# A change to a kernel

A Trainium2 kernel in raw Bass. Each change is traced through the code before it is run; then its result is given, and at the end why.

## The inputs

The reference program's inputs, by name, type and shape:

~~~text
x: float32 [8, 256, 128]
ctx_768: float32 [8, 256, 96]
L0_xattn_W_Q: float32 [128, 128]
L0_xattn_W_K: float32 [96, 128]
L0_xattn_W_V: float32 [96, 128]
L0_xattn_W_O: float32 [128, 128]
L0_xattn_ln_lat_g: float32 [128]
L0_xattn_ln_lat_b: float32 [128]
L0_xattn_ln_in_g: float32 [96]
L0_xattn_ln_in_b: float32 [96]
L0_ffn_W_r: float32 [128, 128]
L0_ffn_W_k: float32 [128, 128]
L0_ffn_W_v: float32 [128, 128]
L0_ffn_mu_r: float32 [128]
L0_ffn_mu_k: float32 [128]
L1_xattn_Wq: float32 [128, 128]
L1_xattn_bq: float32 [128]
L1_xattn_Wk: float32 [96, 128]
L1_xattn_bk: float32 [128]
L1_xattn_Wv: float32 [96, 128]
L1_xattn_bv: float32 [128]
L1_xattn_W1: float32 [128, 256]
L1_xattn_b1: float32 [256]
L1_xattn_W2: float32 [256, 128]
L1_xattn_b2: float32 [128]
L1_ffn_router_w: float32 [8, 128]
L1_ffn_w_gate: float32 [8, 256, 128]
L1_ffn_w_up: float32 [8, 256, 128]
L1_ffn_w_down: float32 [8, 128, 256]
L2_xattn_Wq: float32 [128, 128]
L2_xattn_bq: float32 [128]
L2_xattn_Wk: float32 [96, 128]
L2_xattn_bk: float32 [128]
L2_xattn_Wv: float32 [96, 128]
L2_xattn_bv: float32 [128]
L2_xattn_Wo: float32 [128, 128]
L2_xattn_bo: float32 [128]
L2_ffn_ln_g: float32 [128]
L2_ffn_ln_b: float32 [128]
L2_ffn_rW: float32 [128, 8]
L2_ffn_rb: float32 [8]
L2_ffn_W1: float32 [8, 128, 256]
L2_ffn_b1: float32 [8, 256]
L2_ffn_W2: float32 [8, 256, 128]
L2_ffn_b2: float32 [8, 128]
L3_xattn_ln1_g: float32 [128]
L3_xattn_ln1_b: float32 [128]
L3_xattn_ln2_g: float32 [96]
L3_xattn_ln2_b: float32 [96]
L3_xattn_Wq: float32 [128, 128]
L3_xattn_bq: float32 [128]
L3_xattn_Wk: float32 [96, 128]
L3_xattn_bk: float32 [128]
L3_xattn_Wv: float32 [96, 128]
L3_xattn_bv: float32 [128]
L3_xattn_Wo: float32 [128, 128]
L3_xattn_bo: float32 [128]
L3_ffn_gate_w: float32 [8, 128]
L3_ffn_w1: float32 [8, 128, 128]
L3_ffn_w2: float32 [8, 128, 128]
L3_ffn_w3: float32 [8, 128, 128]
L3_ffn_w1s: float32 [1, 128, 128]
L3_ffn_w2s: float32 [1, 128, 128]
L3_ffn_w3s: float32 [1, 128, 128]
~~~

## The kernel

This version passes the check below. Parts that the changes do not touch are left out, as marked.

~~~python
from contextlib import ExitStack
import concourse.bass as bass
from concourse import mybir
import numpy as np
F32 = mybir.dt.float32
BF16 = mybir.dt.bfloat16
F16 = mybir.dt.float16
ALU = mybir.AluOpType
ACT = mybir.ActivationFunctionType
AX = mybir.AxisListType.X
P = 128
B = 8
T = 256
D = 128
C = 96
NT = B * T // P
EPS = 1e-5
NBLK = 4
BLK = B * T // NBLK
BT = BLK // P
E = 8
# ... lines 22 to 29 left out
PACKS = {
# ... lines 31 to 37 left out
    "moe2": [("router", 8), ("rb", 8), ("xg", 1), ("xb", 1), ("w1", 2048), ("b1", 16), ("w2", 2048), ("b2", 128)],
    "att3": [("wq", 128), ("wk", 128), ("wv", 128), ("bq", 1), ("bk", 1), ("bv", 128), ("wo", 128), ("bo", 128),
             ("xg", 1), ("xb", 1), ("cg", 1), ("cb", 1)],
    "moe3": [("router", 8), ("w1", 9 * 128), ("w3", 9 * 128), ("w2", 9 * 128)],
}
STAGES = [s for s in PACKS if s != "consts"]
ATT = ("att0", "att1", "att2")
FLOWS = {"att0": ("att0", "att1"), "att2": ("att2",)}
MOE = ("moe1", "moe2", "moe3")
# ... lines 47 to 52 left out
PER_BATCH = {s: (1, 8) for s in ATT}
PER_MIX = {"ffn0": (1, 8)}
ALL_ATT = {s: (1, 8) for s in (*ATT, "att3")}
# ... lines 56 to 62 stand in the diff
    "var_ready": {**PER_BATCH, **NORM_GROUPS},
    "rstd_ready": {**PER_BATCH, **NORM_GROUPS},
    "z_ready": {**PER_BATCH, **{s: (4, 1) for s in AT_ONCE}},
    "zt_psum": {**PER_BATCH, **{s: (4, 1) for s in AT_ONCE}, "att3": (8, 1)},
    "zt_ready": {**PER_BATCH, **{s: (4, 1) for s in AT_ONCE}, "att3": (8, 1)},
    "x_plus": {"moe2": (2, 1)},
    "x_updated": {**ALL_ATT, "moe1": (8, 4), "moe2": (8, 4), "moe3": (1, 4)},
# ... lines 70 to 77 left out
    "xb_ready": {s: (1, 8) for s in ("att1", "att2", "att3")},
    "qk0_ready": PER_BATCH, "qkrest_ready": PER_BATCH, "qk1_ready": PER_BATCH, "qk2_ready": PER_BATCH,
    "v0_ready": PER_BATCH, "vrest_ready": PER_BATCH, "v1_ready": PER_BATCH, "v2_ready": PER_BATCH,
    "rows_psum": {s: (H[s], 8) for s in ATT},
    "max_done": {s: (H[s], 8) for s in ATT},
    "max_split": {s: (3, 8) for s in ATT},
# ... lines 84 to 86 left out
    "cols_psum": {s: (H[s], 8) for s in ATT},
    "exp_ready": {s: (H[s], 8) for s in ATT},
    "low_by_dve": {s: (len(LOW_BY_DVE[s]), 8) for s in ATT},
    "low_by_pool": {s: (H[s] - len(LOW_BY_DVE[s]), 8) for s in ATT},
    "sums_done": {s: (H[s], 8) for s in ATT},
# ... lines 92 to 156 left out
def build(nc, args, out):
    counts = Counts()
    done = counts.done
    with ExitStack() as ctx:
        def sb(name, shape, dt=F32):
            return ctx.enter_context(nc.sbuf_tensor(name, shape, dt))
        sem = {name: ctx.enter_context(nc.semaphore(name)) for name in EVENTS}
# ... lines 164 to 172 left out
        x_sb = sb("x_sb", [P, NT, D])
# ... lines 174 to 190 left out
        stats = sb("stats", [P, NT, 6])
# ... lines 192 to 241 left out
        TURN, SIDE = 4, 7
# ... lines 243 to 258 left out
        def head_number(s, a, u):
            return B * sum(H[t] for t in ATT[:ATT.index(s)]) + a * H[s] + u
# ... lines 261 to 266 left out
        def buf(s, b):
            return (B * ATT.index(s) + b) % 3
        def steps_of(flow):
            stages = FLOWS[flow]
            last = B * len(stages)
            def at(g):
                if g < 0:
                    return stages[0], g
                return (stages[g // B], g % B) if g < last else (stages[-1], B + g - last)
# ... lines 276 to 280 left out
            return [b if flow == "att0" and valid(b) else None for b in (g - 4, g - 5, g - 6)]
# ... lines 282 to 288 stand in the diff
            return 0 <= b < B
        def wait(eng, name, stage, b, k=None):
            value = done(name, stage, b, k)
            if isinstance(value, int) and value <= 0:
                return
            eng.wait_ge(sem[name], value)
        def before(stage):
            names = [s for s in STAGES if s != "ffn0"]
            return names[names.index(stage) - 1] if names.index(stage) else None
        def after(stage):
            return STAGES[STAGES.index(stage) + 1]
        def wait_x(eng, stage):
            prev = before(stage)
            if prev:
                eng.wait_ge(sem["x_updated"], done("x_updated", prev, 99))
        def uses(s, b):
            return [st for st in ATT for i in range(B)
                    if buf(st, i) == buf(s, b) and (ATT.index(st), i) <= (ATT.index(s), b)]
# ... lines 307 to 312 left out
        def _(sp):
            xin = args["x"].rearrange("(n p) d -> p n d", p=P)
            cin = args["ctx"].rearrange("(n p) d -> p n d", p=P)
            sp.dma_start(x_sb[:, 0:2, :], xin[:, 0:2, :]).then_inc(loaded["x0"], 16)
# ... lines 317 to 319 left out
            sp.dma_start(x_sb[:, 2:, :], xin[:, 2:, :]).then_inc(loaded["x"], 16)
# ... lines 321 to 324 left out
            for s in ("moe1", "att2", "att3"):
                sp.dma_start(pack[s][:, 0:cols[s]], args[s]).then_inc(loaded[s], 16)
            for flow in FLOWS:
                if flow == "att2":
                    sp.wait_ge(sem["x_updated"], done("x_updated", "moe1", 99))
                    sp.dma_start(pack["moe2"][:, 0:cols["moe2"]], args["moe2"]).then_inc(loaded["moe2"], 16)
# ... lines 331 to 351 left out
            sp.wait_ge(sem["x_updated"], done("x_updated", "moe2", 99))
            sp.dma_start(pack["moe3"][:, 0:cols["moe3"]], args["moe3"]).then_inc(loaded["moe3"], 16)
            def spread(first, last):
                at = slice(first * BLK, (last + 1) * BLK)
                wait(sp, "wt_ready", "moe3", 0, last)
# ... lines 357 to 359 left out
            def store(blk):
                wait(sp, "x_updated", "moe3", blk)
                sp.dma_start(out.rearrange("(n p) d -> p n d", p=P)[:, blk * BT:(blk + 1) * BT, :],
                             x_sb[:, blk * BT:(blk + 1) * BT, :]).then_inc(stored, 16)
            for blk in range(NBLK):
# ... lines 365 to 368 left out
                for e in range(E):
                    n = blk * E + e
                    if n >= 2:
                        wait(sp, "zs_ready", "moe3", (n - 2) // E, (n - 2) % E)
# ... lines 373 to 376 left out
            store(NBLK - 1)
            sp.wait_ge(stored, 16 * NBLK)
        @block.vector
        def _(dve):
# ... lines 381 to 385 left out
            def take_stats(s, n, context):
# ... lines 387 to 394 left out
                for t in range(2):
                    last = dve.bn_stats(stats[:, t, :], x_sb[:, 2 * n + t, :])
                if context:
                    for t in range(2):
                        last = dve.bn_stats(stats[:, 2 + t, :], ctx_sb[:, 2 * n + t, :])
                last.then_inc(sem["stats_taken"], 1)
                wait(dve, "stats_taken", s, n)
                for t in range(4 if context else 2):
                    last = dve.bn_aggr(moments[:, t, :], stats[:, t, :])
                last.then_inc(sem["moments_ready"], 1)
            def apply_norm(s, n, context):
                wait(dve, "rstd_ready", s, n)
                wait(dve, "moments_ready", s, n)
                wait(dve, "zt_psum", s, n - 1)
                for t in range(2):
                    last = dve.tensor_scalar(z[:, t, :], x_sb[:, 2 * n + t, :], moments[:, t, 0:1], rstd[:, 0, t:t + 1],
                                             ALU.subtract, ALU.mult)
                if context:
                    for t in range(2):
                        cn = ctx_sb[:, 2 * n + t, :]
# ... lines 415 to 434 stand in the diff
                for t in tiles:
                    last = dve.tensor_scalar(z[:, t, :], x_sb[:, t, :], moments[:, t, 0:1], rstd[:, 0, t:t + 1],
                                             ALU.subtract, ALU.mult)
                    if t % 4 == 3:
                        last.then_inc(sem["z_ready"], 1)
            def plus_norm(s, g):
                tiles = GROUPS[g]
                wait(dve, "zt_psum", s, 0, tiles[-1] // BT)
                for t in tiles:
                    last = dve.tensor_scalar(z[:, t, :], x_sb[:, t, :], moments[:, t, 0:1], rstd[:, 1, t:t + 1],
# ... lines 445 to 447 left out
                for t in range(tiles[0], tiles[-1], BT):
                    last = dve.tensor_tensor(x_sb[:, t:t + BT, :], x_sb[:, t:t + BT, :], z[:, t:t + BT, :], ALU.add)
# ... lines 450 to 479 left out
            def residual(s, d):
# ... lines 481 to 486 left out
                dve.tensor_tensor(x_sb[:, 2 * d:2 * d + 2, :],
                                  ps[:, bank, 0:2 * D].rearrange("p (t c) -> p t c", t=2), base, ALU.add)\
                    .then_inc(sem["x_updated"], 1)
# ... lines 490 to 508 left out
            def attention(flow):
                first = FLOWS[flow][0]
                nxt = after(FLOWS[flow][-1])
                dve.wait_ge(loaded[first], 16)
# ... lines 513 to 515 left out
                for tail, heads, (s, p), (sm, m), (sa, a), (sd, d), (sn, n) in steps_of(flow):
# ... lines 517 to 521 left out
                    for u in range(heads):
# ... lines 523 to 574 left out
                        if tail == 1 and u == 1:
                            stats_all(nxt, 0, GROUPS[0])
                        if tail == 1 and u == 4:
                            apply_all(nxt, 0, GROUPS[0])
                        if tail == 2 and u == 5:
                            route_logits(nxt, 0)
            def mix_take_stats(f):
                s = "ffn0"
                wait(dve, "x_updated", "att0", f)
                wait(dve, "mix_rstd_ready", s, f - 1)
                for t in range(2):
                    last = dve.bn_stats(mix_stats[:, t, :], x_sb[:, 2 * f + t, :])
# ... lines 587 to 591 left out
            def mix_apply_norm(f):
# ... lines 593 to 596 left out
                for t in range(2):
                    last = dve.tensor_scalar(z[:, 2 + t, :], x_sb[:, 2 * f + t, :], mix_moments[:, t, 0:1],
# ... lines 599 to 606 left out
                                                    op0=ALU.mult, op1=ALU.add)
                last.then_inc(sem["mix_ready"], 1)
# ... lines 609 to 616 stand in the diff
                        wait(dve, "s_psum", s, m)
# ... lines 618 to 627 stand in the diff
                        bv = par(s, "bv").unsqueeze(1).to_broadcast([P, 2, D])
                        dve.tensor_tensor(v2[:, p % 3, :, :], ps[:, 1, 0:2 * D].rearrange("p (t c) -> p t c", t=2), bv,
# ... lines 630 to 641 left out
                    if valid(d):
                        wait(dve, "proj_psum", s, d)
                        wait(dve, "xb_ready", s, d)
                        dve.tensor_tensor(x_sb[:, 2 * d:2 * d + 2, :], ps[:, 6, 0:2 * D].rearrange("p (t c) -> p t c", t=2),
# ... lines 646 to 651 stand in the diff
                n = len(GROUPS[g])
# ... lines 653 to 661 left out
            def route_logits(s, g):
                chain, over, idx, lgg, rtg, rsg, wg = router_of(s, g)
                lp = logits_at(GROUPS[g]).rearrange("p (n e) -> p n e", e=E)
                wait(dve, "logits_psum", s, 0, g)
                if s == "moe2":
                    rb = par(s, "rb").unsqueeze(1).to_broadcast([P, len(GROUPS[g]), E])
                    chain(dve.tensor_tensor(lgg, lp, rb, ALU.add))
                else:
                    chain(dve.tensor_copy(lgg, lp))
                chain(dve.tensor_reduce(rsg[0], lgg, AX, ALU.max))
                dve.tensor_tensor(rtg[0], lgg, over(rsg[0]), ALU.subtract).then_inc(sem["route_exp_in"], 1)
# ... lines 673 to 688 left out
            def route_weights(s, g):
# ... lines 690 to 694 left out
                else:
                    chain(dve.tensor_tensor(rtg[2], rtg[2], over(rsg[3]), ALU.mult))
                    chain(dve.tensor_reduce(rsg[0], rtg[2], AX, ALU.add))
                    if s == "moe2":
# ... lines 699 to 703 left out
            def add_bias_of_block(i):
                s = "moe2"
                wait(dve, "bias_psum", s, 0, i)
                wait(dve, "x_updated", s, 0, i + 2)
                xs = x_sb[:, i * BT:(i + 1) * BT, :]
                dve.tensor_tensor(xs, xs, ps[:, 6, :].rearrange("p (t c) -> p t c", t=BT), ALU.add)\
                    .then_inc(sem["bias_added"], 1)
                wait(dve, "bias_added", s, 0, i)
            def beside_first_block(s, e):
                if e == 1:
                    if s == "moe2":
                        plus_norm(s, 1)
                    route_logits(s, 1)
# ... lines 717 to 720 left out
                if s == "moe2" and e >= 4:
# ... lines 722 to 727 left out
            def add_y(s, blk, e):
                wait(dve, "y_psum", s, blk, e)
                wait(dve, "x_updated", s, blk, e - 1)
                for t in range(BT):
                    xt = x_sb[:, bass.ds(blk * BT + t, 1), :].rearrange("p a d -> p (a d)")
                    w = weights[:, bass.ds(blk * BT + t, 1), e:e + 1].rearrange("p a d -> p (a d)")
# ... lines 734 to 740 stand in the diff
                            wait(dve, "gate_done", s, blk, 2 * e + c)
                            wait(dve, "y_psum", s, blk, e - 2)
                            dve.tensor_tensor(ht[:, e % 2, c, :], ps[:, 2 * c + 1, :], gated[:, c, :], ALU.mult)\
                                .then_inc(sem["h_ready"], 1)
                    if first and e == 0:
                        route_pick(s, 0)
                        route_weights(s, 0)
                    if e >= 1:
                        add_y(s, blk, e - 1)
                    elif not first:
# ... lines 751 to 756 stand in the diff
                    route_pick(s, 0)
                    route_weights(s, 0)
                stats_all(s, 1, GROUPS[1])
                apply_all(s, 1, GROUPS[1])
                if s == "moe2":
                    plus_norm(s, 0)
                if s == "moe3":
                    for blk in range(NBLK):
# ... lines 765 to 780 left out
                        xs = x_sb[:, blk * BT:(blk + 1) * BT, :]
                        dve.tensor_tensor(xs, xs, ps[:, 4 + blk % 2, :].rearrange("p (t c) -> p t c", t=BT), ALU.add)\
# ... lines 783 to 790 stand in the diff
                    attention(s)
                elif s in ("ffn0", "att1"):
                    continue
                elif s == "att3":
                    single_head()
                else:
                    experts(s)
# ... lines 798 to 804 stand in the diff
                ts = slice(tiles[0], tiles[-1] + 1)
                a, b = (1.0 + EPS, EPS * EPS) if s in ("moe2", "att3") else (1.0, EPS)
                last = pool.tensor_scalar(var_eps[:, 0, ts], moments[:, ts, 1], a, b, ALU.mult, ALU.add)
                rows = 1
                if s == "moe2":
                    last = pool.tensor_scalar(var_eps[:, 1, ts], moments[:, ts, 1], 1.0, EPS, ALU.mult, ALU.add)
                    rows = 2
                last.then_inc(sem["var_ready"], 1)
                wait(pool, "var_ready", s, 0, g)
                pool.tensor_tensor(rstd[:, 0:rows, ts], var_eps[:, 0:rows, ts], neghalf[:, 0:rows, ts], ALU.pow)\
                    .then_inc(sem["rstd_ready"], 1)
# ... lines 816 to 828 left out
            def add_bias(s, d):
                wait(pool, "mixed", "ffn0", 99) if s == "att1" and d == B - 1 else None
                wait(pool, "x_updated", s, d - 1)
                bo = par(s, "bo").unsqueeze(1).to_broadcast([P, 2, D])
                pool.tensor_tensor(xb[:, :, :], x_sb[:, 2 * d:2 * d + 2, :], bo, ALU.add).then_inc(sem["xb_ready"], 1)
# ... lines 834 to 839 left out
            def attention(flow):
                first = FLOWS[flow][0]
                nxt = after(FLOWS[flow][-1])
                make_rstd(first, 0, first == "att0")
                total = B * len(FLOWS[flow])
                for tail, heads, (s, p), (sm, m), (sa, a), (sd, d), (sn, n) in steps_of(flow):
# ... lines 846 to 848 left out
                    for u in range(heads):
# ... lines 850 to 870 left out
                        if u == 3 and tail == 1:
                            make_rstd_all(nxt, 0, GROUPS[0])
# ... lines 873 to 889 left out
                        if u == 6 and f2 is not None:
                            wait(pool, "gated", "ffn0", f2)
                            xs = x_sb[:, 2 * f2:2 * f2 + 2, :]
# ... lines 893 to 899 left out
            for s in STAGES:
                if s in FLOWS:
                    attention(s)
# ... lines 903 to 912 stand in the diff
                            make_rstd_all("moe3", 0, GROUPS[0])
                        add_bias(s, d)
        @block.scalar
        def _(act):
            act.wait_ge(const_ready, 1)
            def copy_turned(s, p):
                wait(act, "zt_psum", s, p)
# ... lines 920 to 926 left out
                else:
# ... lines 928 to 937 stand in the diff
                    if s in ("moe2", "att3"):
                        last = nc.scalar.activation(dst, src, ACT.Identity, bias=par(s, "xb"), scale=par(s, "xg"))
                    else:
                        last = nc.scalar.activation(dst, src, ACT.Copy)
                    last.then_inc(sem["zt_ready"], 1)
# ... lines 943 to 948 left out
            def attention(flow):
                first = FLOWS[flow][0]
                nxt = after(FLOWS[flow][-1])
                act.wait_ge(loaded[first], 16)
                copy_turned(first, 0)
                total = B * len(FLOWS[flow])
                for tail, heads, (s, p), (sm, m), (sa, a), (sd, d), (sn, n) in steps_of(flow):
# ... lines 956 to 958 left out
                    for u in range(heads):
                        if u == 3 and valid(d):
# ... lines 961 to 965 left out
                            nc.scalar.activation(ot[:, :], ps[:, SIDE, 0:T], ACT.Copy).then_inc(sem["ot_ready"], 1)
# ... lines 967 to 1009 left out
                    if valid(m):
                        wait(act, "maxt_psum", sm, m)
                        if tail + total > 1 or flow == "att2":
                            sb_, mb = (sm, m - 1) if m else (ATT[ATT.index(sm) - 1], B - 1)
                            act.wait_ge(maxrow_in[buf(sb_, mb)], maxrow_total(sb_, mb))
                        rows = 3 * H[sm]
                        nc.scalar.activation(maxt[0:rows, :], ps[0:rows, SIDE, 0:T // 2].bitcast(BF16), ACT.Copy)\
# ... lines 1017 to 1019 left out
                    if tail == 1:
                        copy_all(nxt, range(3))
                    if tail == 2:
                        route_exp(nxt, 0)
            def route_exp(s, g):
                ts = slice(GROUPS[g][0], GROUPS[g][-1] + 1)
# ... lines 1026 to 1031 left out
            def beside_first_block(s, e):
                if e == 0 and s == "moe3":
                    for i in range(NBLK - 1):
                        copy_weights(s, i)
                if e == 0:
                    copy_all(s, range(3, 4))
                if e == 2:
                    route_exp(s, 1)
                if s == "moe2" and 3 <= e < 3 + NBLK:
                    copy_weights(s, e - 3)
                if s == "moe3" and e == 5:
                    copy_weights(s, NBLK - 1)
# ... lines 1044 to 1055 stand in the diff
                                .then_inc(sem["zt_ready"], 1)
                        wait(act, "qk_psum", s, p)
# ... lines 1058 to 1060 left out
                            .then_inc(sem["qk_ready"], 1)
                    if valid(d):
# ... lines 1063 to 1068 stand in the diff
                                             scale=scale).then_inc(sem["nbias_ready"], 1)
                        wait(act, "nbias_ready", s, m)
# ... lines 1071 to 1075 left out
                        last.then_inc(sem["p_ready"], 1)
                    if valid(d):
# ... lines 1078 to 1088 stand in the diff
                        wait(act, "up_psum", s, blk, k)
                        if s == "moe1":
                            wait(act, "h_ready", s, blk, k - 2)
                            nc.scalar.activation(gated[:, c, :], ps[:, 2 * c, :], ACT.Silu).then_inc(sem["gate_done"], 1)
                        else:
                            wait(act, "y_psum", s, blk, e - 2)
                            nc.scalar.activation(ht[:, e % 2, c, :], ps[:, 2 * (e % 2) + c, :], ACT.Gelu,
# ... lines 1096 to 1101 stand in the diff
                        for i in range(E + 1):
                            wait(act, "up_psum", s, blk, i)
                            wait(act, "h_ready", s, blk, i - 2) if i >= 2 else wait(act, "h_ready", s, blk - 1)
                            nc.scalar.activation(gated[:, i % 2, :], ps[:, 2 * (i % 2), :], ACT.Silu)\
                                .then_inc(sem["gate_done"], 1)
                            if blk == 0 and i < E:
# ... lines 1108 to 1115 stand in the diff
                if s in ("ffn0", *ATT):
                    continue
                act.wait_ge(loaded[s], 16)
                if s == "att3":
# ... lines 1120 to 1123 left out
        def _(pe):
            pe.wait_ge(const_ready, 1)
            def turn(s, p):
# ... lines 1127 to 1131 left out
                        last = pe.transpose(ps[0:C, TURN, T + t * P:T + (t + 1) * P], ctx_sb[:, 2 * p + t, :], ident)
                last.then_inc(sem["zt_psum"], 1)
# ... lines 1134 to 1140 stand in the diff
                    last.then_inc(sem["zt_psum"], 1)
            def logits(s, g):
                pe.wait_ge(loaded[s], 16)
                wait(pe, "zt_ready", s, 0, GROUPS[g][-1] // 4)
                for t in GROUPS[g]:
# ... lines 1146 to 1148 left out
            def turn_weights(s, i):
                wait(pe, "weights_ready", s, 0, 0 if i < NBLK - 1 else 1)
                if i and wt_bank(s, i) == wt_bank(s, i - 1):
                    wait(pe, "wt_ready", s, 0, i - 1)
                for t in range(BT):
                    last = pe.transpose(ps[0:E, wt_bank(s, i), t * P:(t + 1) * P], weights[:, i * BT + t, :], ident)
                last.then_inc(sem["wt_psum"], 1)
            def biases(s, i):
                wait(pe, "wt_ready", s, 0, i)
                wait(pe, "bias_added", s, 0, i - 1) if i else wait(pe, "zt_ready", s, 0)
                for t in range(BT):
                    last = pe.matmul(ps[:, 6, t * D:(t + 1) * D], wt[:, (i * BT + t) * P:(i * BT + t + 1) * P],
                                     par(s, "b2", E), start=True, stop=True)
                last.then_inc(sem["bias_psum"], 1)
            def beside_first_block(s, e):
                if e == 0 and s == "moe3":
                    for i in range(NBLK - 1):
                        turn_weights(s, i)
                if e == 0:
                    turn_all(s, range(3, 4))
                if e == 1:
                    if s == "moe3":
                        wait(pe, "wt_ready", s, 0, NBLK - 2)
                    logits(s, 1)
                if s == "moe2" and 3 <= e < 3 + NBLK:
                    wait(pe, "route_exp_in", s, 0, 1)
                    turn_weights(s, e - 3)
                if s == "moe2" and e >= 4:
                    biases(s, e - 4)
                if s == "moe3" and e == 5:
# ... lines 1179 to 1228 left out
            def attention(flow):
                first = FLOWS[flow][0]
                nxt = after(FLOWS[flow][-1])
                pe.wait_ge(loaded[first], 16)
                turn(first, 0)
                total = B * len(FLOWS[flow])
                for tail, heads, (s, p), (sm, m), (sa, a), (sd, d), (sn, n) in steps_of(flow):
# ... lines 1236 to 1243 left out
                    for u in range(heads):
                        if valid(a) and u < H[sa]:
                            columns(sa, a, u)
                        if u == 0 and valid(p):
                            wait(pe, "zt_ready", s, p)
# ... lines 1249 to 1254 left out
                        if u == 2 and (f1 is not None or f2 is not None):
                            wait(pe, "qk_ready", s, p)
                            wait(pe, "x_updated", sd, d - 1)
# ... lines 1258 to 1295 left out
                        if u == 8 and valid(d) and sd == "att1":
# ... lines 1297 to 1299 left out
                            for t in range(2):
                                for c in range(2):
                                    last = pe.matmul(ps[:, SIDE, t * D:(t + 1) * D], hid[:, c, t * P:(t + 1) * P],
# ... lines 1303 to 1311 left out
                    if valid(m):
                        wait(pe, "max_ready", sm, m)
                        wait(pe, "v_ready", s, p)
                        wait(pe, "x_updated", sd, d) if sd == "att1" else None
                        wait(pe, "gate_ready", "ffn0", f1) if f1 is not None else None
                        rows_of = 3 * H[sm]
                        for t in range(2):
                            last = pe.transpose(ps[0:rows_of, SIDE, t * 64:(t + 1) * 64].bitcast(BF16),
                                                negmax_parts[:, t, 0:rows_of], ident16[:, :])
                        last.then_inc(sem["maxt_psum"], 1)
                    if valid(n):
                        wait(pe, "qk_ready", s, p)
                        wait(pe, "hid_ready", sd, d) if sd == "att1" else wait(pe, "x_updated", sd, d)
# ... lines 1325 to 1330 left out
                    if tail == 1:
                        wait(pe, "max_done", FLOWS[flow][-1], 99)
# ... lines 1333 to 1341 stand in the diff
                turn_context(0)
# ... lines 1343 to 1349 stand in the diff
                            .then_inc(sem["qk_psum"], 1)
                    if valid(d):
                        wait(pe, "p_ready", s, d)
                        wait(pe, "pt_ready", s, d - 1)
                        for kt in range(2):
                            for t in range(2):
# ... lines 1356 to 1361 stand in the diff
                            last = pe.matmul(ps[:, 1, t * D:(t + 1) * D], ct[:, p % 2, t * P:(t + 1) * P],
                                             par(s, "wv", C), start=True, stop=True)
                        last.then_inc(sem["v_psum"], 1)
                        if p % 2 == 1 and p < B - 1:
                            turn_context(p // 2 + 1)
                    if valid(d):
# ... lines 1368 to 1373 stand in the diff
                                                 v2[:, d % 3, kt, :], start=(kt == 0), stop=(kt == 1))
# ... lines 1375 to 1382 left out
                    if valid(d):
                        wait(pe, "ot_ready", s, d - 1)
# ... lines 1385 to 1392 stand in the diff
                if isinstance(blk, int) and blk == 0 and e == 0:
                    wait_x(pe, s)
                wait(pe, "x_updated", s, blk, e - 2)
                for t in range(BT):
                    for c in range(2):
                        k = 2 * e + c
                        last = pe.matmul(ps[:, 4 + e % 2, t * D:(t + 1) * D], ht[:, e % 2, c, t * P:(t + 1) * P],
# ... lines 1400 to 1406 stand in the diff
                        if s == "moe1":
                            wait(pe, "h_ready", s, blk, k - 2)
                            if first and k == 0:
                                wait(pe, "route_exp_in", s, 0, 0)
                            products = (("wg", 2 * c), ("wu", 2 * c + 1))
                        else:
                            wait(pe, "h_ready", s, blk, k - 4)
                            if first and k == 0:
                                wait(pe, "route_exp_in", s, 0, 0)
                            products = (("w1", 2 * (e % 2) + c),)
                        for name, bank in products:
                            last = pe.matmul(ps[:, bank, :], par(s, name)[:, k * P:(k + 1) * P],
                                             zt[:, bass.ds(2 * blk, 2), 1:1 + T], start=True, stop=True)
                        last.then_inc(sem["up_psum"], 1)
                    if e >= 1:
                        down(s, blk, e - 1)
                    elif not first:
# ... lines 1424 to 1429 stand in the diff
                        for i in range(E + 2):
# ... lines 1431 to 1444 left out
                            if i >= 1:
# ... lines 1446 to 1448 left out
                                if q == 0:
                                    wait_x(pe, s) if blk == 0 else None
                                    wait(pe, "x_updated", s, blk - 2)
                                for t in range(BT):
# ... lines 1453 to 1457 left out
                            if blk == 0 and i < E:
# ... lines 1459 to 1472 stand in the diff
                elif s == "att3":
# ... lines 1474 to 1547 left out
~~~

## The check

Each version is built for the chip and then run in the instruction-level simulator with its race detector on. The run must end, and the outputs must be finite and agree with the reference within bounds. A version can fail by a data race, a semaphore race, a deadlock, NaN or inf, wrong values, a read of memory that it has not written, or a refusal by the build. The simulator fills memory that was never written with NaN and refuses most reads of bytes that still belong to an earlier tile. The race detector takes semaphore waits and drains, with what follows from them, as order. Queue order serves between TensorE's matmuls and transposes, except in the row-tile case below; on another engine it does not order a compute instruction's write after an earlier compute instruction's read, whatever the distance. It also counts as data races, when nothing orders them, two engines on one PSUM bank and 32-partition quadrant, reads included; two matmuls from different row tiles of one tiling mode into one bank and quadrant; and two Pool instructions in which different Q7 cores both read or both write the same 16 partitions, the cores being counted from each operand's start partition. A wait on an engine's compute instruction covers its earlier compute instructions. Most reads of SBUF or PSUM bytes last written under another tensor's name are refused, padding included.

## Change 1, to the kernel above

~~~diff
--- before.py
+++ after.py
@@ -56,7 +56,7 @@
 AT_ONCE = ("moe1", "moe2", "att3", "moe3")
 GROUPS = (range(0, NT - BT), range(NT - BT, NT))
 ROUTE_STEPS = {"moe1": 20, "moe2": 21, "moe3": 17}
-NORM_GROUPS = {s: (2 if s in MOE else 1, 1) for s in AT_ONCE}
+NORM_GROUPS = {s: (2, 1) for s in AT_ONCE}
 EVENTS = {
     "stats_taken": {**PER_BATCH, **NORM_GROUPS},
     "moments_ready": {**PER_BATCH, **NORM_GROUPS},
@@ -282,7 +282,11 @@
         def logits_at(tiles):
             return ps[:, 1 if tiles[0] in GROUPS[0] else SIDE, tiles[0] * E:(tiles[-1] + 1) * E]
         def turn_bank(s, i):
-            return (0, 1, 0, 6)[i] if s in MOE else i
+            return (0, 1, 0, 6)[i] if s in MOE else (6, SIDE, 6, 6)[i]
+        def turn_event(s, i):
+            return 4 if s == "att3" and i == 3 else i
+        def context_event(i):
+            return 4 + i if i else 3
         def wt_bank(s, i):
             return (2, 3, SIDE, SIDE)[i] if s == "moe3" else SIDE
         def valid(b):
@@ -415,20 +419,24 @@
                         last = dve.tensor_scalar(cn, cn, moments[:, 2 + t, 0:1], rstd[:, 0, 2 + t:3 + t],
                                                  ALU.subtract, ALU.mult)
                 last.then_inc(sem["z_ready"], 1)
-            def stats_all(s, g=0, tiles=range(NT)):
+            def stats_all(s, g, tiles):
                 if tiles[-1] == NT - 1:
                     wait_x(dve, s)
+                elif before(s) in MOE:
+                    wait(dve, "x_updated", before(s), tiles[-1] // BT, E - 1)
                 else:
                     wait(dve, "x_updated", before(s), tiles[-1] // 2)
                 wait(dve, "rstd_ready", before(s), 99)
                 for t in tiles:
                     last = dve.bn_stats(stats[:, t, :], x_sb[:, t, :])
                 last.then_inc(sem["stats_taken"], 1)
+                moments_all(s, g, tiles)
+            def moments_all(s, g, tiles):
                 wait(dve, "stats_taken", s, 0, g)
                 for t in tiles:
                     last = dve.bn_aggr(moments[:, t, :], stats[:, t, :])
                 last.then_inc(sem["moments_ready"], 1)
-            def apply_all(s, g=0, tiles=range(NT)):
+            def apply_all(s, g, tiles):
                 wait(dve, "moments_ready", s, 0, g)
                 wait(dve, "rstd_ready", s, 0, g)
                 wait(dve, "zt_psum", before(s), 99)
@@ -609,8 +617,8 @@
             def single_head():
                 s = "att3"
                 dve.wait_ge(loaded[s], 16)
-                stats_all(s)
-                apply_all(s)
+                stats_all(s, 1, GROUPS[1])
+                apply_all(s, 1, GROUPS[1])
                 for step in range(B + 2):
                     p, m, d = step, step - 1, step - 2
                     if valid(m):
@@ -618,10 +626,14 @@
                         dve.tensor_reduce(negmax[:, :, 0:1].rearrange("p t h -> p (t h)"),
                                           ps[:, 2, :].rearrange("p (t k) -> p t k", t=2), AX, ALU.max, negate=True)\
                             .then_inc(sem["smax_ready"], 1)
+                    if step >= 3 and 2 * (step - 3) in GROUPS[0]:
+                        wait(dve, "x_updated", s, step - 3)
+                        for t in range(2 * (step - 3), 2 * (step - 3) + 2):
+                            last = dve.bn_stats(stats[:, t, :], x_sb[:, t, :])
+                        if step == B:
+                            last.then_inc(sem["stats_taken"], 1)
                     if step == B:
-                        stats_all("moe3", 0, GROUPS[0])
-                    if step == B + 1:
-                        route_logits("moe3", 0)
+                        moments_all("moe3", 0, GROUPS[0])
                     if valid(p):
                         wait(dve, "v_psum", s, p)
                         wait(dve, "pv_psum", s, p - 3)
@@ -646,6 +658,8 @@
                                           xb[:, :, :], ALU.add).then_inc(sem["x_updated"], 1)
                     if step == B:
                         apply_all("moe3", 0, GROUPS[0])
+                    if step == B + 1:
+                        route_logits("moe3", 0)
             steps_taken = {}
             def router_of(s, g):
                 ts = slice(GROUPS[g][0], GROUPS[g][-1] + 1)
@@ -734,7 +748,7 @@
                     last = dve.scalar_tensor_tensor(out=xt, in0=ps[:, 4 + e % 2, t * D:(t + 1) * D],
                                                     scalar=w, in1=xt, op0=ALU.mult, op1=ALU.add)
                 last.then_inc(sem["x_updated"], 1)
-            def block_of(s, blk, first):
+            def block_of(s, blk, first=False, final=False):
                 for e in range(E):
                     if s == "moe1":
                         for c in range(2):
@@ -751,6 +765,10 @@
                         add_y(s, blk - 1, E - 1)
                     if first:
                         beside_first_block(s, e)
+                    if final and e == 1:
+                        stats_all("att3", 0, GROUPS[0])
+                    if final and e == 3:
+                        apply_all("att3", 0, GROUPS[0])
             def experts(s):
                 dve.wait_ge(loaded[s], 16)
                 if s == "moe3":
@@ -783,8 +801,10 @@
                             .then_inc(sem["x_updated"], 1)
                     return
                 block_of(s, 0, True)
-                with dve.Fori(1, NBLK) as blk:
-                    block_of(s, blk, False)
+                with dve.Fori(1, NBLK - 1 if s == "moe2" else NBLK) as blk:
+                    block_of(s, blk)
+                if s == "moe2":
+                    block_of(s, NBLK - 1, final=True)
                 add_y(s, NBLK - 1, E - 1)
             for s in STAGES:
                 if s in FLOWS:
@@ -798,7 +818,7 @@
         @block.gpsimd
         def _(pool):
             pool.wait_ge(const_ready, 1)
-            def make_rstd_all(s, g=0, tiles=range(NT)):
+            def make_rstd_all(s, g, tiles):
                 wait(pool, "moments_ready", s, 0, g)
                 wait(pool, "z_ready", before(s), 99)
                 wait(pool, "x_plus", "moe2", 99) if s == "att3" else None
@@ -903,10 +923,9 @@
                 if s in ("ffn0", *ATT):
                     continue
                 pool.wait_ge(loaded[s], 16)
-                if s in MOE:
-                    make_rstd_all(s, 1, GROUPS[1])
-                else:
-                    make_rstd_all(s)
+                if s == "att3":
+                    make_rstd_all(s, 0, GROUPS[0])
+                make_rstd_all(s, 1, GROUPS[1])
                 if s == "att3":
                     for d in range(B):
                         if d == B - 2:
@@ -928,10 +947,10 @@
                     last = nc.scalar.activation(dst, ps[:, TURN, 0:T], ACT.Copy)
                 last.then_inc(sem["zt_ready"], 1)
             def copy_all(s, chunks=range(4)):
-                if s in MOE and chunks[0] == 0:
+                if chunks[0] == 0:
                     act.wait_ge(loaded[s], 16)
                 for i in chunks:
-                    wait(act, "zt_psum", s, 0, i)
+                    wait(act, "zt_psum", s, 0, turn_event(s, i))
                     wait(act, "qk_psum", before(s), 99) if s in MOE else None
                     dst = zt[:, 2 * i:2 * i + 2, 1:1 + T]
                     src = ps[:, turn_bank(s, i), :].rearrange("p (b t) -> p b t", b=2)
@@ -1044,12 +1063,11 @@
             def single_head():
                 s = "att3"
                 scale = float(D) ** -0.5
-                copy_all(s)
                 for step in range(B + 2):
                     p, m, d = step, step - 1, step - 2
                     if valid(p):
                         if p % 2 == 0:
-                            wait(act, "zt_psum", s, 0, 4 + p // 2)
+                            wait(act, "zt_psum", s, 0, context_event(p // 2))
                             wait(act, "v_psum", s, p - 1)
                             nc.scalar.activation(ct[:, :, :], ps[0:C, 7, :].rearrange("p (b t) -> p b t", b=2),
                                                  ACT.Identity, bias=par(s, "cb", C), scale=par(s, "cg", C))\
@@ -1063,6 +1081,8 @@
                         wait(act, "pt_psum", s, d)
                         wait(act, "pv_psum", s, d - 1)
                         nc.scalar.activation(pt[:, :], ps[:, 3, :], ACT.Copy).then_inc(sem["pt_ready"], 1)
+                    if step == B + 1:
+                        copy_all("moe3", range(3))
                     if valid(m):
                         wait(act, "smax_ready", s, m)
                         nc.scalar.activation(nbias[:, :], negmax[:, :, 0:1].rearrange("p t h -> p (t h)"), ACT.Copy,
@@ -1078,11 +1098,11 @@
                         wait(act, "ot_psum", s, d)
                         wait(act, "proj_psum", s, d - 1)
                         nc.scalar.activation(ot[:, :], ps[:, 5, 0:T], ACT.Copy).then_inc(sem["ot_ready"], 1)
-                    if step == B:
-                        copy_all("moe3", range(3))
+                    if step == 0:
+                        copy_all(s, range(3, 4))
                     if step == B + 1:
                         route_exp("moe3", 0)
-            def block_of(s, blk, first=False):
+            def block_of(s, blk, first=False, final=False):
                 for e in range(E):
                     for c in range(2):
                         k = 2 * e + c
@@ -1096,6 +1116,8 @@
                                                  bias=par(s, "b1")[:, k:k + 1]).then_inc(sem["h_ready"], 1)
                     if first:
                         beside_first_block(s, e)
+                    if final and 5 <= e < 8:
+                        copy_all("att3", range(e - 5, e - 4))
             def experts(s):
                 if s == "moe3":
                     for blk in range(NBLK):
@@ -1108,8 +1130,10 @@
                                 beside_first_block(s, i)
                     return
                 block_of(s, 0, True)
-                with act.Fori(1, NBLK) as blk:
+                with act.Fori(1, NBLK - 1 if s == "moe2" else NBLK) as blk:
                     block_of(s, blk)
+                if s == "moe2":
+                    block_of(s, NBLK - 1, final=True)
             for s in STAGES:
                 if s in FLOWS:
                     attention(s)
@@ -1134,7 +1158,7 @@
             def turn_all(s, chunks=range(4)):
                 for i in chunks:
                     wait(pe, "z_ready", s, 0, i)
-                    if s in MOE and i == 2:
+                    if i == 2:
                         wait(pe, "zt_ready", s, 0, 0)
                     for t in range(4):
                         last = pe.transpose(ps[:, turn_bank(s, i), t * P:(t + 1) * P], z[:, 4 * i + t, :], ident)
@@ -1333,9 +1357,8 @@
                         turn_all(nxt, range(3))
             def single_head():
                 s = "att3"
-                turn_all(s)
                 def turn_context(i):
-                    wait(pe, "zt_ready", s, 0, 4 + i - 1)
+                    wait(pe, "zt_ready", s, 0, context_event(i - 1) if i else 1)
                     for t in range(4):
                         last = pe.transpose(ps[0:C, 7, t * P:(t + 1) * P], ctx_sb[:, 4 * i + t, :], ident)
                     last.then_inc(sem["zt_psum"], 1)
@@ -1343,7 +1366,7 @@
                 for step in range(B + 2):
                     p, m, d = step, step - 1, step - 2
                     if valid(p):
-                        wait(pe, "zt_ready", s, 0, 4 + p // 2)
+                        wait(pe, "zt_ready", s, 0, context_event(p // 2))
                         wait(pe, "qk_ready", s, p - 1)
                         pe.matmul(ps[:, 0, 0:T], par(s, "wq"), zt[:, p, 1:1 + T], start=True, stop=True)
                         pe.matmul(ps[:, 0, T:2 * T], par(s, "wk", C), ct[:, p % 2, :], start=True, stop=True)\
@@ -1356,6 +1379,8 @@
                                 last = pe.transpose(ps[:, 3, kt * T + t * P:kt * T + (t + 1) * P],
                                                     prob[:, t, kt * P:(kt + 1) * P], ident)
                         last.then_inc(sem["pt_psum"], 1)
+                    if step == B + 1:
+                        turn_all("moe3", range(3))
                     if valid(p):
                         wait(pe, "v_ready", s, p - 1)
                         for t in range(2):
@@ -1368,6 +1393,7 @@
                         wait(pe, "pt_ready", s, d)
                         wait(pe, "v_ready", s, d)
                         wait(pe, "o_ready", s, d - 1)
+                        wait_x(pe, s) if d == 0 else None
                         for t in range(2):
                             for kt in range(2):
                                 last = pe.matmul(ps[:, 4, t * D:(t + 1) * D], pt[:, kt * T + t * P:kt * T + (t + 1) * P],
@@ -1385,8 +1411,9 @@
                         turn_o(s, d, 5)
                         wait(pe, "x_updated", s, d - 1)
                         project_o(s, d, 6)
-                    if step == B:
-                        turn_all("moe3", range(3))
+                    if step == 0:
+                        turn_all(s, range(3, 4))
+                    if step == B + 1:
                         logits("moe3", 0)
             def down(s, blk, e):
                 wait(pe, "h_ready", s, blk, 2 * e + 1)
@@ -1400,7 +1427,7 @@
                                          par(s, "wd" if s == "moe1" else "w2")[:, k * P:(k + 1) * P],
                                          start=(c == 0), stop=(c == 1))
                 last.then_inc(sem["y_psum"], 1)
-            def block_of(s, blk, first):
+            def block_of(s, blk, first=False, final=False):
                 for e in range(E):
                     for c in range(2):
                         k = 2 * e + c
@@ -1424,6 +1451,8 @@
                         down(s, blk - 1, E - 1)
                     if first:
                         beside_first_block(s, e)
+                    if final and 4 <= e < 7:
+                        turn_all("att3", range(e - 4, e - 3))
             def experts(s):
                 if s == "moe3":
                     for blk in range(NBLK):
@@ -1459,14 +1488,16 @@
                                 beside_first_block(s, i)
                     return
                 block_of(s, 0, True)
-                with pe.Fori(1, NBLK) as blk:
-                    block_of(s, blk, False)
+                with pe.Fori(1, NBLK - 1 if s == "moe2" else NBLK) as blk:
+                    block_of(s, blk)
+                if s == "moe2":
+                    block_of(s, NBLK - 1, final=True)
                 down(s, NBLK - 1, E - 1)
             for s in STAGES:
                 if s in ("ffn0", "att1"):
                     continue
                 pe.wait_ge(loaded[s], 16)
-                if s not in MOE:
+                if s in ATT:
                     wait_x(pe, s)
                 if s in ATT:
                     attention(s)
~~~

### Trace

1. Hunks in order.
   - `NORM_GROUPS` gives att3 two groups.
   - `turn_bank` for att3 becomes (6, 7, 6, 6). `turn_event` and `context_event` are new.
   - `stats_all` gains a MOE branch, and `moments_all` is split out.
   - DVE `single_head`: only group 1 stays up front; moe3 `bn_stats` is spread over steps 3 to 8, with `moments_all` at 8; `route_logits` moves to the end of step 9.
   - DVE `block_of(final)`: att3 stats at e=1, apply at e=3. `Fori` is shortened for moe2, with block 3 peeled off.
   - Pool: two att3 `make_rstd_all` calls.
   - ACT: att3 chunks 0..2 copied at e=5..7, chunk 3 at step 0; moe3 copies at step 9.
   - PE: att3 turns at e=4..6, chunk 3 at the end of step 0; moe3 turns inside step 9, logits at its end. `wait_x` moves from the stage start to before bank 4.

2. Do the att3 zt_psum events match their numbers? PE order is chunks 0, 1, 2 (events 0, 1, 2), `turn_context(0)` (3), chunk 3 at the end of step 0 (4), then contexts 1, 2, 3 at steps 1, 3, 5 (5, 6, 7). `context_event` gives 3, 5, 6, 7 and `turn_event(att3, 3)` gives 4. The total of 8 matches `"att3": (8, 1)`. ACT zt_ready order: chunks 0..2, ct at step 0 (3), chunk 3 (4), ct at steps 2, 4, 6 (5, 6, 7). Equal. Step 6 on PE reads zt[:, 6] (chunk 3, event 4) after waiting for event 7.

3. Group counts. BT = 4, so the groups are tiles 0..11 and 12..15. DVE raises stats_taken and moments_ready for att3 g0 (block 3, e=1), att3 g1, moe3 g0 (step 8), moe3 g1. Pool raises rstd_ready in the same order. z_ready for att3 is 3 then 1, making 4.

4. Is x final for tiles 0..11 when att3 stats run at e=1 of block 3? At e=0 `add_y(s, blk - 1, E - 1)` raises x_updated (2, 7), and `wait(dve, "x_updated", before(s), tiles[-1] // BT, E - 1)` is exactly (moe2, 2, 7). Biases are added beside block 0 and `plus_norm` ran there too, so both precede that increment. Block 3 `add_y` touches tiles 12..15 only.

5. Does that early work overwrite something still read? `stats` and `moments` were read by moe2 on DVE; the wait on DVE's own (2, 7) covers all earlier DVE work. Pool's reads of moments are covered by `wait(dve, "rstd_ready", before(s), 99)`. z[0:12] was read by PE, for which apply waits zt_psum moe2, 99, and by DVE's plus adds, which the (2, 7) wait covers. Pool's rstd and var_eps rewrites follow moments_ready from a DVE that had waited for moe2's rstd_ready; Pool also waits z_ready and x_plus. These orders hold.

6. Banks in block 3. moe2 ups use 0..3 and y uses 4, 5.
   - Chunk 0 goes to bank 6, last read by DVE bias adds, earlier than z_ready att3 0.
   - Chunk 1 goes to bank 7. Its logits were read by DVE, covered the same way, and its wt by ACT, for which `biases` waited wt_ready up to block 3 on PE.
   - Chunk 2 goes to bank 6 after `wait(pe, "zt_ready", s, 0, 0)`, now unconditional for i == 2.
   - `turn_context(0)` writes bank 7 after zt_ready event 1.
   - Chunk 3 writes bank 6 after step 0's wait for event 3, which covers the chunk 2 copy. `project_o` of d=0 writes bank 6 in step 2, after event 5, past ACT's event 4.

7. zt. ACT writes zt[:, 0:6] while block 3 reads zt[:, 6:8]. Reads by blocks 0..2 are earlier on PE than the transposes whose zt_psum ACT awaits. Chunk 3 overwrites 6:8 after zt_psum event 4, which follows every moe2 matmul.

8. Deadlock in block 3? DVE e=3 apply needs Pool, which needs moments and moe2 events, and the att3 pack, which is loaded early. PE e=4 waits z_ready 0, with `down` for e=3 needing x_updated (3, 1), already given at DVE e=2. ACT e=5 copies chunk 0 after the gelus of k=10, 11, whose ups PE issued at e=5. PE e=6 wants zt_ready 0 and h_ready 8 for k=12, both available. ACT e=6 and 7 need events 1 and 2, issued at PE e=5 and 6. It advances.

9. Is the removed PE `wait_x` missed before bank 4? Step 0 writes banks 0 and 1 after zt_ready 3, an ACT instruction later than all moe2 gelus, which were the readers of 0..3. Banks 2 and 3 are covered by the same wait. Banks 4 and 5 were read by DVE `add_y`; `wait_x(pe, s) if d == 0` precedes the first pv matmul and `turn_o` into 5 follows it. The removal is made good.

10. moe3 stats inside att3. Steps 3..8 take d = 0..5, tiles 0..11. At step 3 x_updated (att3, 0) was raised in DVE step 2, so the wait can end and it covers the att3 bn_aggr reads of `stats`. At step 8, d=5 was raised in step 7; then `last.then_inc(sem["stats_taken"], 1)` and `moments_all` waits for it. Pool's att3 reads of moments ended before rstd_ready, which both att3 applies waited for. Pool at d=6 waits for moe3 moments before `add_bias(6)`, while DVE reaches moments first in step 8 and needs xb_ready 6 later. No cycle.

11. Step 9. PE turns moe3 chunk 0 to bank 0, chunk 1 to bank 1, before the `v_ready` wait for d=7. Can DVE still read bank 1 for v of p=7? That read was in DVE step 7, and z_ready moe3 comes from step 8's apply, so the z_ready wait covers it. For bank 0, the qk copy of p=7 on ACT must be over: the score matmul lines are left out, but ACT's step 8 work for m=7 follows its step 7 qk copy and feeds p_ready 7, which PE waited for at the top of step 9. ACT publishes pt_ready 7 before `copy_all("moe3")`; PE's chunk 2 waits zt_ready moe3 0, then pv waits pt_ready. Advances. zt[:, 0:6] is guarded by `wait(act, "qk_psum", before(s), 99)`.

12. logits moe3 writes bank 1 after zt_ready chunk 2, so after the chunk 1 copy. DVE reads it at the end of step 9, after the last residual, which depends on PE work issued before logits. The first moe3 products are in left-out lines; whether they wait for this read is not printed, and the read was in step 9 before too, though earlier in it.

13. Legality: new calls use existing operand forms; fp32 transposes into 2 KiB banks and 512 columns are unchanged. pack att3 is loaded early and `act.wait_ge(loaded[s], 16)` now runs for att3 chunk 0. Integer blk = 3 in `bass.ds` is the form block 0 uses.

14. No fault follows from the printed lines. The riskiest new accesses are the att3 transposes into banks 6 and 7 during moe2's last block; `wait(pe, "z_ready", s, 0, i)` and the i == 2 zt_ready wait close them. The remaining doubt is the unseen moe3 start on bank 1. The forecast is a pass.

Verdict before the run: it passes the check (chance of passing: 83 in 100).

### Result

The version passed the check.

## Why change 1 passed

A near version deadlocked:

~~~text
DeadlockException: Deadlock detected!
simulate(): machine quiescent with 29 timeline(s) still parked — deadlock:
  Core 0: DVE waits for ACT, ACT waits for PE, PE waits for DVE.
  The program has branches, so an instruction said to be still to come may never run.
  Core 0: DVE is stuck at I-2149 (EventSemaphore, just before kernel.py:745): gate_done (Sem176) is 10 and must be >= 11. ACT I-6412 (Activation, kernel.py:1099) would add 1, but comes 1 instruction after I-6411, where ACT is stuck; 57 more instructions would add to it.
  Core 0: ACT is stuck at I-6411 (EventS
~~~

From that version to this one (the hunks that bear on the fault; 19 others are left out):

~~~diff
--- before.py
+++ after.py
@@ -1412,5 +1428,5 @@
                                          start=(c == 0), stop=(c == 1))
                 last.then_inc(sem["y_psum"], 1)
-            def block_of(s, blk, first=False, last=False):
+            def block_of(s, blk, first=False, final=False):
                 for e in range(E):
                     for c in range(2):
@@ -1436,5 +1452,5 @@
                     if first:
                         beside_first_block(s, e)
-                    if last and 4 <= e < 7:
+                    if final and 4 <= e < 7:
                         turn_all("att3", range(e - 4, e - 3))
             def experts(s):
@@ -1476,5 +1492,5 @@
                     block_of(s, blk)
                 if s == "moe2":
-                    block_of(s, NBLK - 1, last=True)
+                    block_of(s, NBLK - 1, final=True)
                 down(s, NBLK - 1, E - 1)
             for s in STAGES:
~~~

On the printed lines the early att3 work is confined to the peeled moe2 block. PE's `block_of` assigns `last = pe.matmul(...)` in every trip. The new flag is named `final`, so `if final and 4 <= e < 7:` stays false except in `block_of(s, NBLK - 1, final=True)`.

The near version named the parameter `last` and tested `if last and 4 <= e < 7:` after that assignment. The test then saw an instruction object, which is true in every block. In moe1 block 0 at e = 4, PE therefore entered `turn_all("att3", ...)` and waited on att3's `z_ready`. DVE first raises that in moe2's last block.

The message fits. By then PE had issued the products for k = 0..9, so `gate_done` stood at 10. DVE wanted 11, for e = 5, c = 0, and ACT stood one instruction before the Silu for k = 10. After that Silu, 57 instructions remain: 5 in block 0, 16 in the loop body, 36 in moe3. That places the stop in moe1 block 0. The cut message does not name PE's instruction, so its place is derived from the code.

The deciding rule is Python's: a parameter is a local name that a later assignment rebinds. With `final`, PE reaches those transposes only when DVE's apply at e = 3 of the same block supplies `z_ready`.

On a chip. No chip run of this version is shown, and a pass in the simulator leaves that open.

The trace in hindsight. The forecast was right. Step 8 decided it: PE, DVE and ACT advance through moe2's last block. It took for granted that the new branches run only there and never checked `final` against the names `block_of` assigns, which is where the near version broke.

Step 4 is false in "`plus_norm` ran there too": for tiles 0..11, `plus_norm(s, 0)` runs in `experts` before block 0, and only `plus_norm(s, 1)` runs beside it. The order still holds.

Steps 11 and 12 leaned on left-out lines, the score products and the start of moe3. The pass settles both doubts for the checker: no race on bank 0 or bank 1 was reported.

To carry over. When a flag parameter is added to a builder function, check that no assignment in its body rebinds that name before the test. Here a reused `last` would switch the branch on in every block and leave PE waiting for work of a later stage.
